# A change to a kernel

A Trainium2 kernel in raw Bass. Each change is traced through the code before it is run; then its result is given, and at the end why.

## The inputs

From the reference program:

~~~python
kernel_name = 'mk_adj_preln_d2_adj_r2_e2e5a5'
~~~

The reference program's inputs, by name, type and shape:

~~~text
x: float32 [32, 256, 128]
adj: float32 [256, 256]
L0_gnn_W1: float32 [128, 128]
L0_gnn_b1: float32 [128]
L0_gnn_W2: float32 [128, 128]
L0_gnn_b2: float32 [128]
L1_gnn_Wg0: float32 [128, 128]
L1_gnn_bg0: float32 [128]
L1_gnn_Wg1: float32 [128, 128]
L1_gnn_bg1: float32 [128]
L1_gnn_Wih: float32 [4, 512, 128]
L1_gnn_Whh: float32 [4, 512, 128]
L1_gnn_bih: float32 [4, 512]
L1_gnn_bhh: float32 [4, 512]
~~~

## The kernel

This version passes the check below. Parts that the changes do not touch are left out, as marked.

~~~python
from contextlib import ExitStack
import concourse.bass as bass
from concourse import mybir
F32 = mybir.dt.float32
BF16 = mybir.dt.bfloat16
ALU = mybir.AluOpType
ACT = mybir.ActivationFunctionType
AX = mybir.AxisListType
P = 128
TINY = 1e-30
E2_MIN = 1e-20
BIG = 1e15
MINOR_MIN = 1e-25
EPS = 1e-5
N_SKIP = 4
GATE = {"i": 0, "f": 1, "g": 2, "o": 3}
def gnn_kernel(nc, x, adj, W1, b1, W2, b2, Wg0, bg0, Wg1, bg1, Wih, Whh, bih, bhh, out):
    BATCH, N, D = x.shape
    NB = N // P
    K = N - 1
    WIDE_STEPS = P - 1
    CH = 16
    STEPS = N // 2
    ROWS = P // 2
    LANES = N // ROWS
    NCH = STEPS // CH
    WIDTH = (64, 128, 64)
    PTS = max(WIDTH)
    FINE = PTS // LANES
    SPAN = 4.0
    SWEEPS = len(WIDTH)
    CUTS = N // 16 - 1
    PAIRS = BATCH // 2
    GROUPS = BATCH // 4
    SLOTS = 4
    PHASE = {p: [(p, t, None) for t in range(p)] for p in range(2, N_SKIP + 1)}
    PHASE[1] = [(1, 0, 0), (1, 0, 1)]
    SETS = PAIRS // SLOTS
    UNITS = []
# ... lines 40 to 44 left out
    NU = len(UNITS)
    W3 = N // 3
    SIX = ((W3 + 1) // 2, W3 // 2)
    assert D == P and NB == 2
    with ExitStack() as ctx:
        def sb(name, shape, dt=F32):
            return ctx.enter_context(nc.sbuf_tensor(name, shape, dt))
        def sem(name):
            return ctx.enter_context(nc.semaphore(name))
        bank = [ctx.enter_context(nc.psum_tensor(f"bank{i}", [P, 512], F32)) for i in range(8)]
# ... lines 55 to 60 left out
        X = sb("X", [P, NB, BATCH, D])
        H = sb("H", [P, NB, BATCH, D])
        O = sb("O", [P, NB, BATCH, D])
# ... lines 64 to 70 left out
        rowsum_T = sb("rowsum_T", [1, N])
        stats = sb("stats", [P, NB, BATCH, 6]); mv = sb("mv", [P, NB, BATCH, 2]); rstd = sb("rstd", [P, NB, BATCH])
        stats2 = sb("stats2", [P, NB, BATCH, 6]); mv2 = sb("mv2", [P, NB, BATCH, 2]); rstd2 = sb("rstd2", [P, NB, BATCH])
        A = sb("A", [P, NB, N]); V = sb("V", [P, NB, N]); tmp = sb("tmp", [P, NB, N])
        deg = sb("deg", [P, 2]); rs = sb("rs", [P, 2]); dg = sb("dg", [P, 2]); dinv = sb("dinv", [P, 2]); pos = sb("pos", [P, 2])
# ... lines 76 to 85 left out
        RT = sb("RT", [P, NB, N]); MT = sb("MT", [P, NB, N]); Rm = sb("Rm", [P, NB, N])
# ... lines 87 to 99 left out
        cnt = sb("cnt", [P, LANES]); lo = sb("lo", [P, LANES]); junk3 = sb("junk3", [P, LANES, 64]); lamj = sb("lamj", [P, 2])
        dl4, q4, r4, gam, delta, aa, bb, zl, zr = (o_rows[:, i:j] for i, j in (
            (0, 4), (4, 8), (8, 12), (12, 14), (14, 16), (16, 18), (18, 20), (20, 22), (22, 24)))
        gmin = sb("gmin", [P, 2]); z = sb("z", [P, 2, N]); ssq = sb("ssq", [P, 2]); zn = sb("zn", [P, 2]); rn = sb("rn", [P, 2])
        nn4 = o_rows[:, 12:16]
        SEGS = 4 * (N // CH)
        uv = o_rows[:, 16:25].rearrange("p r n -> p (r n)")[:, 0:SEGS * 2 * (CH + 2)].rearrange("p (c e i) -> p c e i", e=2, i=CH + 2)
        vt_flat, pm_flat = (m[:].rearrange("p b n -> p (b n)") for m in (VT, Pm))
        seg = vt_flat[:, 0:4 * SEGS].rearrange("p (c o e) -> p c o e", o=2, e=2)
        term1 = vt_flat[:, 4 * SEGS:8 * SEGS].rearrange("p (h c e) -> p h c e", h=2, e=2)
        term0 = pm_flat[:, 0:2 * SEGS].rearrange("p (c e) -> p c e", e=2)
        lead = pm_flat[:, 2 * SEGS:4 * SEGS].rearrange("p (q c e) -> p q c e", q=4, e=2)
        segm = pm_flat[:, 4 * SEGS:5 * SEGS]
        prod = sb("prod", [P, 4, 2, 2]); lmag = sb("lmag", [P, 4, 2]); lmax = sb("lmax", [P, 4])
        rec = Wl[:].rearrange("p i k g d -> p (i k g d)")[:, 2048:2048 + 4 * (N // CH) * (CH + 1)].rearrange("p (q c i) -> p q c i", q=4, i=CH + 1)
        nbs = drow
        Zk, U, UT = Gs, A, V
        cut = {n: sb(f"cut_{n}", [P, 2, CUTS]) for n in ("e", "sg", "t", "a", "b", "g", "ok", "st", "w")}
        b16 = sb("b16", [P, 2, 16]); b32 = sb("b32", [P, 2, 8]); b64 = sb("b64", [P, 2, 4]); b128 = sb("b128", [P, 2, 2])
        pick = sb("pick", [P, 2, 8]); sig = sb("sig", [P, 2]); s1 = sb("s1", [P, 2]); s2 = sb("s2", [P, 2])
        w_rows = Wl[:].rearrange("p i k g d -> p (i k g d)").rearrange("p (r n) -> p r n", n=512)
        aggs, hid = w_rows[:, 0:2], w_rows[:, 2:4]
        b2bc = sb("b2bc", [P, D]); bg0m = sb("bg0m", [P, NB, D]); bg1m = sb("bg1m", [P, N])
        bg1row = sb("bg1row", [1, D])
        third = Wl[:].rearrange("p i k g d -> p (i k g d)")[:, 0:2 * 3 * 2 * SLOTS * W3].rearrange("p (e t a w) -> p e t a w", e=2, t=3, a=2 * SLOTS)
        HT = O[:].rearrange("p b a d -> p (b a d)").rearrange("p (a n) -> p a n", n=N)
        h_rows = H[:].rearrange("p b a d -> p (b a d)").rearrange("p (r n) -> p r n", n=N)
        gates = h_rows[:, 0:4 * SLOTS].rearrange("p (q g) n -> p q g n", g=4)
        cell, hst, ig, tc = (h_rows[:, (4 + i) * SLOTS:(5 + i) * SLOTS] for i in range(4))
        S = {n: sem(n) for n in """x_in adj_in w_in b_in lw_in consts dve_link colsum deg_rdy root0 diag_rdy drow_rdy lap_rdy
            lt_rdy adjT_rdy adjT_cp wlt_ps wlt_cp biases
            x_ready xrow_act xrow_dve sigma_ready root_ready vrow_ready half_ready beta_ready g1_ready c_ready y_ready
            p_ready vel_ready half_upd t1_ready t0_ready low_upd y01_ready y0_ready sigt_ready pool_link ncv_ready pm_ready pvc_ready ncp_ready prow_ready dot_ready u_ready upd
            ln_stats ln_root ln_rstd ln_norm
            wy_act wy_pool wy_pe d_rows d_rdy poly_half sgn_ready chg_ready sweep_ps sweep_used ends_in ends_ps down_cp loc_in loc_ps sgn_carry
            z_norm z_root z_signed zt_ps zt_cp u_ps u_cp
            hT_ps hT_cp hw_ps hw_cp l0_agg l0_hids l1_y_ps l1_z_ps l0_o l0_os l0_y l0_x ln2_stats ln2_root ln2_norm ln2_relu
            l1_agg l1_aggs l1_y l1_ys l1_agg2 l1_agg2s l1_z l1_zs bgm_ps
            third_rdy gate_ps gate_act cell_rdy tanh_rdy h_rdy ig_rdy tr_ps out_add out_dma""".split()}
        block = ctx.enter_context(nc.Block())
        def halves(t):
            return t.rearrange("p (b n) -> p b n", b=NB)
        def window(c, p, t, part):
            if part is not None:
                return HT[:, 2 * c + part:2 * c + part + 1, :]
            if p == 2:
                return HT[:, 2 * c:2 * c + 2, t * P:(t + 1) * P]
            if p == 3:
                q = c % SLOTS
                return third[:, c // SLOTS % 2, t, 2 * q:2 * q + 2, :]
            o = (t % 2) * P
            return HT[:, 2 * c:2 * c + 2, o + t // 2:o + P:2]
        def sixth(rows, t, s):
            r, i = (3 * s + t) % 2, (3 * s + t) // 2
            return HT[:, rows, r * P + i:r * P + i + 3 * (SIX[s] - 1) + 1:3]
        def gate_at(p, q, i):
            n = 256 if p == 1 else 2 * (N // p)
            if p == 4:
                return bank[2 * q][:, n * i:n * (i + 1)]
            return bank[2 * q + i // 2][:, 256 * (i % 2):256 * (i % 2) + n]
        @block.sync
        def _(sp):
            sp.dma_start(adj_sb[:], adj.rearrange("(b p) n -> p b n", p=P)).then_inc(S["adj_in"], 16)
            xv = x.rearrange("a (p b) d -> p b a d", b=NB)
            for b in range(NB):
                sp.dma_start(X[:, b], xv[:, b]).then_inc(S["x_in"], 16)
            for t, w in ((W1s, W1), (W2s, W2), (Wg0s, Wg0), (Wg1s, Wg1)):
                sp.dma_start(t[:], w).then_inc(S["w_in"], 16)
            for i, w in enumerate((Wih, Whh)):
                sp.dma_start(Wl[:, i], w.rearrange("k (g p) d -> p k g d", p=P)).then_inc(S["lw_in"], 16)
            with nc.allow_non_contiguous_dma(reason="bias columns"):
                for i, w in enumerate((b1, bg1)):
                    sp.dma_start(bias_col[:, i:i + 1], w.rearrange("(p o) -> p o", o=1)).then_inc(S["b_in"], 16)
# ... lines 173 to 177 left out
            ov = out.rearrange("a (p b) d -> p b a d", b=NB)
            for c in range(PAIRS):
                sp.wait_ge(S["out_add"], c + 1)
                for b in range(NB):
                    sp.dma_start(ov[:, b, 2 * c:2 * c + 2], X[:, b, 2 * c:2 * c + 2]).then_inc(S["out_dma"], 16)
            sp.wait_ge(S["out_dma"], 16 * NB * PAIRS)
        @block.gpsimd
        def _(pool):
            g = nc.gpsimd
            for t, val in ((ident, 0.0), (ones, 1.0), (below, 1.0)):
# ... lines 188 to 208 left out
            for k in range(K):
# ... lines 210 to 230 left out
                pool.wait_ge(S["pvc_ready"], k + 1)
                g.tensor_tensor(t1[:, b0:2, 0], t0[:, b0:2, 0], pvc[:, b0:2], ALU.subtract).then_inc(S["t1_ready"], 1)
            def wy(i):
                act, me = S["wy_act"], S["wy_pool"]
                if i == 0:
# ... lines 236 to 238 left out
                    ins.then_inc(me, 1)
                elif i == 1:
                    pool.wait_ge(act, 2)
                    g.affine_select(out=Pm[:], in_=Gs[:], compare_op=ALU.is_gt, fill=0.0, base=0,
                                    pattern=[[-P, NB], [1, N]], channel_multiplier=-1).then_inc(me, 1)
                elif i == 2:
                    pool.wait_ge(act, 4)
                    g.tensor_tensor(RT[:], ident[:], PmT[:], ALU.subtract).then_inc(me, 1)
                    g.tensor_tensor(MT[:], ident[:], PmT[:], ALU.add).then_inc(me, 1)
                elif i < 17 and i % 2 == 1:
                    r = (i - 3) // 2
                    pool.wait_ge(act, 5 + 3 * r)
                    g.tensor_tensor(IP[:], ident[:], Pm[:], ALU.add).then_inc(me, 1)
                elif i == 18:
                    pool.wait_ge(act, 27)
                    g.tensor_tensor(Yn[:], Yn[:], ident[:], ALU.add).then_inc(me, 1)
                    pool.wait_ge(me, 12)
                    g.tensor_tensor(Yn[:], Yn[:], ident[:], ALU.add).then_inc(me, 1)
                elif i == 21:
                    pool.wait_ge(act, 30)
                    g.tensor_tensor(QTp[:].rearrange("p b (r i) -> p b i r", r=2), QT[:].rearrange("p b (i r) -> p b i r", r=2),
# ... lines 260 to 273 left out
        def _(act):
            a = nc.scalar.activation
            act.wait_ge(S["adjT_rdy"], 1)
            for j in range(NB):
                a(adjT[:, j].rearrange("p (r b i) -> p b i r", r=2, b=NB), bank[6][:, j * N:(j + 1) * N].rearrange("p (b i r) -> p b i r", b=NB, r=2),
                  ACT.Copy).then_inc(S["adjT_cp"], 1)
            act.wait_ge(S["deg_rdy"], 1)
            a(sq[:], deg[:], ACT.Sqrt).then_inc(S["root0"], 1)
            for k in range(K):
# ... lines 283 to 287 left out
                a(root[:], sigma[:], ACT.Sqrt).then_inc(S["root_ready"], 1)
                a(vrow[:, c0:N], bank[3][:, c0:N], ACT.Copy).then_inc(S["vrow_ready"], 1)
                if k == P + 64:
                    act.wait_ge(S["ln_stats"], 1)
                    a(rstd[:], mv[:, :, :, 1], ACT.Sqrt).then_inc(S["ln_root"], 1)
            act.wait_ge(S["c_ready"], K)
            a(sc[:], cc[:], ACT.Sqrt).then_inc(S["wy_act"], 1)
            def evac(dst, src, scale=1.0):
                a(dst[:], halves(bank[src][:]), ACT.Copy, scale=scale).then_inc(S["wy_act"], 1)
            def wy(i):
                if 1 <= i <= 21:
                    act.wait_ge(S["wy_pe"], i)
                if i == 1:
                    evac(Gs, 1); evac(VT, 2)
                elif i == 2:
                    evac(PmT, 1)
                elif 3 <= i <= 16:
                    if i % 2 == 1:
                        act.wait_ge(S["wy_pool"], 4 + (i - 3) // 2)
                        evac(Pm, 1); evac(PmT, 2)
                    else:
                        evac(RT, 3)
                elif i == 17:
                    evac(Rm, 1)
                elif i == 18:
                    evac(Yn, 2, -1.0)
                elif i == 19:
                    evac(RT, 1)
                elif i == 20:
                    evac(RVT, 2)
                elif i == 21:
                    evac(QT, 1, -1.0)
            for s in range(SWEEPS):
                w = WIDTH[s]
                for c in range(NCH):
                    u = s * NCH + c
                    for h in range(2):
                        act.wait_ge(S["poly_half"], 2 * u + h + 1)
                        if u:
                            act.wait_ge(S["chg_ready"], 2 * u + h - 1)
                        o = 8 * h
                        a(sgn[:, o + 1:o + 9, 0:w], poly[:, o + 2:o + 10, 0:w], ACT.Sign).then_inc(S["sgn_ready"], 1)
                    act.wait_ge(S["chg_ready"], 2 * u + 1)
                    if c + 1 < NCH:
                        a(sgn[:, 0, 0:w], poly[:, CH + 1, 0:w], ACT.Sign).then_inc(S["sgn_carry"], 1)
                    else:
                        a(sgn[:, 0], unit_row, ACT.Sign).then_inc(S["sgn_carry"], 1)
                    if 1 <= u <= 21:
                        wy(u)
                    if 22 <= u < 24:
                        for q in range(4):
                            act.wait_ge(S["wlt_ps"], 4 * (u - 22) + q + 1)
                            a(WlT[:, u - 22, q], bank[4 + q % 2][:].rearrange("p (g d) -> p g d", g=4), ACT.Copy).then_inc(S["wlt_cp"], 1)
                act.wait_ge(S["ends_ps"], s + 1)
                a(down[:, :, 0:w], bank[6][:, 0:2 * w].rearrange("p (i w) -> p i w", w=w), ACT.Copy).then_inc(S["down_cp"], 1)
            for c in range(PAIRS + 1):
                if c < PAIRS:
                    act.wait_ge(S["hT_ps"], c + 1)
                    if c >= 2:
                        act.wait_ge(S["hw_ps"], c - 1)
                    a(aggs[:, c % 2], bank[2 + c % 2][:], ACT.Relu).then_inc(S["hT_cp"], 1)
                if c >= 1:
                    e = c - 1
                    act.wait_ge(S["hw_ps"], e + 1)
                    a(H[:, :, 2 * e:2 * e + 2].rearrange("p b a d -> p a b d"), bank[4 + e % 2][:].rearrange("p (a b d) -> p a b d", a=2, b=NB),
                      ACT.Copy).then_inc(S["hw_cp"], 1)
            act.wait_ge(S["z_norm"], 1)
            a(zn[:], ssq[:], ACT.Sqrt).then_inc(S["z_root"], 1)
            act.wait_ge(S["zt_ps"], 1)
            a(Zk[:], halves(bank[1][:]), ACT.Copy).then_inc(S["zt_cp"], 1)
            act.wait_ge(S["u_ps"], 1)
            a(U[:], halves(bank[2][:]), ACT.Copy).then_inc(S["u_cp"], 1)
            act.wait_ge(S["u_ps"], 2)
            a(UT[:], halves(bank[3][:]), ACT.Copy).then_inc(S["u_cp"], 1)
            for c in range(PAIRS + 5):
                if c < PAIRS:
                    act.wait_ge(S["l0_agg"], c + 1)
                    if c >= 2:
                        act.wait_ge(S["l0_o"], c - 1)
                    a(hid[:, c % 2], bank[c % 2][:], ACT.Relu, bias=bias_col[:, 0:1]).then_inc(S["l0_hids"], 1)
                if c >= 4 and c % 2 == 0 and (c - 4) // 2 < GROUPS:
                    gr = (c - 4) // 2
                    act.wait_ge(S["ln2_stats"], gr + 1)
                    a(rstd2[:, :, 4 * gr:4 * gr + 4], mv2[:, :, 4 * gr:4 * gr + 4, 1], ACT.Sqrt).then_inc(S["ln2_root"], 1)
                if c >= 6 and c % 2 == 0:
                    gr = (c - 6) // 2
                    for e in (2 * gr, 2 * gr + 1):
                        act.wait_ge(S["ln2_norm"], e + 1)
                        a(H[:, :, 2 * e:2 * e + 2], H[:, :, 2 * e:2 * e + 2], ACT.Relu).then_inc(S["ln2_relu"], 1)
            for c in range(PAIRS):
                act.wait_ge(S["l1_agg"], c + 1)
                a(aggs[:, c % 2], bank[c % 2][:], ACT.Copy).then_inc(S["l1_aggs"], 1)
                act.wait_ge(S["l1_ys"], c + 1)
                a(H[:, :, 2 * c:2 * c + 2], H[:, :, 2 * c:2 * c + 2], ACT.Relu).then_inc(S["l1_y"], 1)
            for c in range(PAIRS):
                act.wait_ge(S["l1_agg2"], c + 1)
                a(aggs[:, c % 2], bank[4 + c % 2][:], ACT.Copy).then_inc(S["l1_agg2s"], 1)
                act.wait_ge(S["l1_zs"], c + 1)
                v = HT[:, 2 * c:2 * c + 2]
                a(v, v, ACT.Relu).then_inc(S["l1_z"], 1)
            for u in range(NU + 1):
                if u < NU:
# ... lines 390 to 394 left out
                    for gt, fn in (("f", ACT.Sigmoid), ("i", ACT.Sigmoid), ("g", ACT.Tanh), ("o", ACT.Sigmoid)):
                        if gt == "f" and t == 0:
                            continue
                        i = GATE[gt]
                        ins = a(gates[:, q, i, 0:n], gate_at(p, q, i), fn, bias=gate_b[:, p - 1, i:i + 1])
                    ins.then_inc(S["gate_act"], 1)
                if u:
# ... lines 402 to 406 left out
        def _(pe):
            mm = nc.tensor.matmul
            idf = ident[:, 0, 0:P]
            def mm256(dst, L, R):
                for m in range(NB):
                    for b in range(NB):
                        last = mm(bank[dst][:, m * N:(m + 1) * N], L[:, b, m * P:(m + 1) * P], R[:, b, :], start=(b == 0), stop=(b == 1))
                return last
            def tr256(dst, src):
                for b in range(NB):
                    for j in range(NB):
                        last = nc.tensor.transpose(bank[dst][:, j * N + b * P:j * N + (b + 1) * P], src[:, b, j * P:(j + 1) * P], idf)
                return last
# ... lines 420 to 455 left out
            last.then_inc(S["d_rdy"], 1)
            def wy(i):
                act, pool, me = S["wy_act"], S["wy_pool"], S["wy_pe"]
                if i == 1:
                    pe.wait_ge(pool, 1)
                    mm256(1, Vh, Vh)
                    tr256(2, Vh).then_inc(me, 1)
                elif i == 2:
                    pe.wait_ge(act, 3)
                    pe.wait_ge(pool, 2)
                    tr256(1, Pm).then_inc(me, 1)
                elif i <= 16:
                    r = (i - 3) // 2
                    if i % 2 == 1:
# ... lines 470 to 472 left out
                    else:
                        pe.wait_ge(act, 6 + 3 * r)
                        pe.wait_ge(pool, 5 + r)
                        mm256(3, IP, RT).then_inc(me, 1)
                elif i == 17:
                    pe.wait_ge(act, 25)
                    tr256(1, RT).then_inc(me, 1)
                elif i == 18:
                    pe.wait_ge(act, 26)
                    mm256(2, MT, Rm).then_inc(me, 1)
                elif i == 19:
                    pe.wait_ge(pool, 13)
                    mm256(1, Yn, RT).then_inc(me, 1)
                elif i == 20:
                    pe.wait_ge(act, 28)
                    mm256(2, RT, VT).then_inc(me, 1)
                elif i == 21:
                    pe.wait_ge(act, 29)
                    mm256(1, RVT, VT).then_inc(me, 1)
            for s in range(SWEEPS):
                w = WIDTH[s]
                for c in range(NCH):
                    u = s * NCH + c
                    if 1 <= u <= 21:
                        wy(u)
                    if 22 <= u < 24:
                        for q in range(4):
                            if u == 22 and q == 0:
                                pe.wait_ge(S["lw_in"], 32)
                            m = 4 * (u - 22) + q
                            if m >= 2:
                                pe.wait_ge(S["wlt_cp"], m - 1)
                            for gt in range(4):
                                last = nc.tensor.transpose(bank[4 + q % 2][:, gt * P:(gt + 1) * P], Wl[:, u - 22, q, gt], idf)
                            last.then_inc(S["wlt_ps"], 1)
                    if c == 0 and s:
                        pe.wait_ge(S["sweep_used"], s)
                    for h in range(2):
                        pe.wait_ge(S["chg_ready"], 2 * u + h + 1)
                        n = 512 // w
                        for o in range(8 * h, 8 * h + 8, n):
                            last = mm(bank[0][:], fold[:].rearrange("p a r -> p (a r)"), chg[:, o:o + n, 0:w], start=(c == 0 and o == 0), stop=(c == NCH - 1 and o == 16 - n))
                        last.then_inc(S["sweep_ps"], 1)
                pe.wait_ge(S["ends_in"], s + 1)
                for o in range(2):
                    last = mm(bank[6 + o][:, 0:2 * w], sel[:, o].rearrange("p a r -> p (a r)"), poly[:, 0:2, 0:w], start=True, stop=True)
                last.then_inc(S["ends_ps"], 1)
                if s == 0:
                    pe.wait_ge(S["loc_in"], 1)
                    for j in range(LANES):
                        mm(bank[7][:, j * P:j * P + w + 1], ind0[0:ROWS, j * P:(j + 1) * P], shift_sum[0:ROWS, 0:w + 1], start=True, stop=True)
                        last = mm(bank[7][:, j * P + w + 1:j * P + w + 2], ind1[0:ROWS, j * P:(j + 1) * P], ones[0:ROWS, 0:1], start=True, stop=True)
                    last.then_inc(S["loc_ps"], 1)
            pe.wait_ge(S["ln_norm"], NB * BATCH)
            pe.wait_ge(S["wy_act"], 30)
            pe.wait_ge(S["wlt_cp"], 8)
            pe.wait_ge(S["w_in"], 64)
            for c in range(PAIRS + 1):
                if c < PAIRS:
                    if c >= 2:
                        pe.wait_ge(S["hT_cp"], c - 1)
                    for j in range(4):
                        last = nc.tensor.transpose(bank[2 + c % 2][:, j * P:(j + 1) * P], H[:, j % 2, 2 * c + j // 2, :], idf)
                    last.then_inc(S["hT_ps"], 1)
                if c >= 1:
                    e = c - 1
                    pe.wait_ge(S["hT_cp"], e + 1)
                    if e >= 2:
                        pe.wait_ge(S["hw_cp"], e - 1)
                    for j in range(4):
                        last = mm(bank[4 + e % 2][:, j * P:(j + 1) * P], aggs[:, e % 2, j * P:(j + 1) * P], W1s[:], start=True, stop=True)
                    last.then_inc(S["hw_ps"], 1)
            pe.wait_ge(S["hw_cp"], PAIRS)
            pe.wait_ge(S["w_in"], 64)
            pe.wait_ge(S["b_in"], 16 * 7)
            pe.wait_ge(S["down_cp"], SWEEPS)
            mm(bank[6][:, 0:D], ones[0:1, :], bias_row[:, 0, :], start=True, stop=True)
            for b in range(NB):
                last = mm(bank[6][0:1, N:2 * N], ones[:, 0:1], adjT[:, b, :], start=(b == 0), stop=(b == 1))
            last.then_inc(S["bgm_ps"], 1)
            pe.wait_ge(S["biases"], 2)
            for b in range(NB):
                mm(bank[5][:, b * P:(b + 1) * P], rowsum_T[:, b * P:(b + 1) * P], bias_row[:, 1, :], start=True, stop=True)
            mm(bank[5][:, N:2 * N], bg1row[:], rowsum_T[:], start=True, stop=True).then_inc(S["bgm_ps"], 1)
            pe.wait_ge(S["z_signed"], 1)
            for j in range(2):
                for b in range(NB):
                    last = nc.tensor.transpose(bank[1][:, b * N + j * P:b * N + (j + 1) * P], z[:, j, b * P:(b + 1) * P], idf)
            last.then_inc(S["zt_ps"], 1)
            pe.wait_ge(S["zt_cp"], 1)
            pe.wait_ge(S["wy_pool"], 14)
            mm256(2, QTp, Zk).then_inc(S["u_ps"], 1)
            mm256(3, Zk, QTp).then_inc(S["u_ps"], 1)
            def aggregate(dst, c, M):
                for a_ in range(2):
                    for b in range(NB):
                        last = mm(bank[dst][:, a_ * N:(a_ + 1) * N], H[:, b, 2 * c + a_, :], M[:, b, :], start=(b == 0), stop=(b == 1))
                return last
            pe.wait_ge(S["u_cp"], 1)
            pe.wait_ge(S["biases"], 3)
            for c in range(PAIRS + 2):
                if c < PAIRS:
                    if c >= 2:
                        pe.wait_ge(S["l0_hids"], c - 1)
                    aggregate(c % 2, c, U).then_inc(S["l0_agg"], 1)
                if 1 <= c <= PAIRS:
                    e = c - 1
                    pe.wait_ge(S["l0_hids"], e + 1)
# ... lines 581 to 585 left out
                if c >= 3 and c % 2:
# ... lines 587 to 589 left out
                    for b in range(NB):
# ... lines 591 to 595 left out
                        last.then_inc(S["l0_x"], 1)
            for c in range(PAIRS + 1):
                if c < PAIRS:
                    pe.wait_ge(S["ln2_relu"], c + 1)
                    if c >= 2:
                        pe.wait_ge(S["l1_aggs"], c - 1)
                    aggregate(c % 2, c, adjT).then_inc(S["l1_agg"], 1)
                if c >= 1:
# ... lines 604 to 607 left out
                    for j in range(4):
                        last = mm(bank[2 + e % 2][:, j * P:(j + 1) * P], aggs[:, e % 2, j * P:(j + 1) * P], Wg0s[:], start=True, stop=True)
                    last.then_inc(S["l1_y_ps"], 1)
            for c in range(PAIRS + 1):
                if c < PAIRS:
                    pe.wait_ge(S["l1_y"], c + 1)
                    if c >= 2:
                        pe.wait_ge(S["l1_agg2s"], c - 1)
                    aggregate(4 + c % 2, c, adjT).then_inc(S["l1_agg2"], 1)
                if c >= 1:
                    e = c - 1
                    pe.wait_ge(S["l1_agg2s"], e + 1)
                    if e >= 2:
                        pe.wait_ge(S["l1_zs"], e - 1)
                    mm(bank[6 + e % 2][:], Wg1s[:], aggs[:, e % 2], start=True, stop=True).then_inc(S["l1_z_ps"], 1)
            def give_back(c, dst):
                for a_ in range(2):
                    for b in range(NB):
                        last = nc.tensor.transpose(bank[dst][:, (b * 2 + a_) * P:(b * 2 + a_ + 1) * P], HT[:, 2 * c + a_, b * P:(b + 1) * P], idf)
                last.then_inc(S["tr_ps"], 1)
            pe.wait_ge(S["wlt_cp"], 8)
            for u, (gr, (p, t, part), q) in enumerate(UNITS):
                c = SLOTS * gr + q
                n = 256 if p == 1 else 2 * (N // p)
                if u < SLOTS:
                    pe.wait_ge(S["l1_z"], PAIRS)
                else:
                    pe.wait_ge(S["gate_act"], u + 1 - SLOTS)
# ... lines 636 to 651 left out
            for q in range(SLOTS):
                c = PAIRS - SLOTS + q
                pe.wait_ge(S["h_rdy"], NU - SLOTS + 1 + q)
                pe.wait_ge(S["out_add"], c - SLOTS + 1)
                give_back(c, 2 * q + 1)
        @block.vector
        def _(dve):
            v = nc.vector
            n_link = [0]
            def link(ins):
                n_link[0] += 1
                ins.then_inc(S["dve_link"], 1)
                dve.wait_ge(S["dve_link"], n_link[0])
            def mark(ins):
                n_link[0] += 1
                return ins.then_inc(S["dve_link"], 1)
            tt, ts, stt = v.tensor_tensor, v.tensor_scalar, v.scalar_tensor_tensor
            dve.wait_ge(S["adj_in"], 16)
            dve.wait_ge(S["consts"], 5)
            link(v.tensor_reduce(rs[:], adj_sb[:], AX.X, ALU.add))
            link(tt(tmp[:], adj_sb[:], ident[:], ALU.mult))
            link(v.tensor_reduce(dg[:], tmp[:], AX.X, ALU.add))
            link(tt(rs[:], rs[:], dg[:], ALU.subtract))
            dve.wait_ge(S["colsum"], 1)
            link(tt(deg[:], rs[:], bank[0][:, 0:2], ALU.add))
# ... lines 677 to 679 left out
            dve.wait_ge(S["root0"], 1)
            link(v.reciprocal(dinv[:], sq[:]))
            link(tt(dinv[:], dinv[:], pos[:], ALU.mult))
            for b in range(NB):
                ins = ts(tmp[:, b], ident[:, b], dinv[:, b:b + 1], None, ALU.mult)
            ins.then_inc(S["diag_rdy"], 1)
            dve.wait_ge(S["drow_rdy"], 1)
            link(v.tensor_copy(drow[:], bank[1][:, 0:N]))
            for b in range(NB):
                link(stt(out=A[:, b], in0=ident[:, b], scalar=rs[:, b:b + 1], in1=adj_sb[:, b], op0=ALU.mult, op1=ALU.subtract))
                ins = stt(out=A[:, b], in0=A[:, b], scalar=dinv[:, b:b + 1], in1=drow[:], op0=ALU.mult, op1=ALU.mult)
            ins.then_inc(S["lap_rdy"], 1)
            dve.wait_ge(S["lt_rdy"], 1)
            link(tt(A[:], A[:], halves(bank[2][:]), ALU.add))
            ts(A[:], A[:], 0.5, None, ALU.mult).then_inc(S["half_upd"], 1)
            dve.wait_ge(S["half_upd"], 1)
            dve.wait_ge(S["consts"], 20)
            NORM_AT = P
            def norm1(k, h):
                n = 2 * (k - NORM_AT) + h
                b, i = divmod(n % (NB * BATCH), BATCH)
                if n < 0:
                    return
                if n == 0:
                    dve.wait_ge(S["x_in"], 32)
                if n < 64:
                    v.bn_stats(stats[:, b, i, :], X[:, b, i, :])
                elif n < 128:
                    ins = v.bn_aggr(mv[:, b, i, :], stats[:, b, i, :])
                    if n == 127:
                        link(ins)
                        ts(mv[:, :, :, 1], mv[:, :, :, 1], EPS, None, ALU.add).then_inc(S["ln_stats"], 1)
                elif n == 134:
                    dve.wait_ge(S["ln_root"], 1)
                    v.reciprocal(stats[:, :, :, 0], rstd[:]).then_inc(S["ln_rstd"], 1)
                elif 140 <= n < 204:
                    b, i = divmod(n - 140, BATCH)
                    if n == 140:
                        dve.wait_ge(S["ln_rstd"], 1)
                    ts(H[:, b, i], X[:, b, i], mv[:, b, i, 0:1], stats[:, b, i, 0:1], ALU.subtract, ALU.mult).then_inc(S["ln_norm"], 1)
            tt(xcol[:], A[:, :, 0:1], below[:, :, 0:1], ALU.mult).then_inc(S["x_ready"], 1)
            for k in range(K):
                c0 = k + 1
                b0 = 0 if k < P - 1 else 1
                bl = range(b0, 2)
                xr = bank[4]
                nb, c, vrow = negbeta[:, k:k + 1], cc[:, k:k + 1], vrow2[:, k % 2]
                norm1(k, 0)
                dve.wait_ge(S["xrow_dve"], k + 1)
                ts(half[:], xr[:, c0:c0 + 1], 0.0, 0.5, ALU.is_ge, ALU.subtract).then_inc(S["half_ready"], 1)
                if k:
                    dve.wait_ge(S["upd"], k)
                for b in bl:
                    e = P if b == 0 else N
                    ins = v.tensor_tensor_reduce(out=junk2[:, b, c0:e], in0=A[:, b, c0:e], in1=xr[:, c0:e], scale=1.0, scalar=0.0,
                                                 op0=ALU.mult, op1=ALU.add, accum_out=y[:, b:b + 1])
                    ins.then_inc(S["y_ready"], 1)
                    if b == (1 if k < WIDE_STEPS else b0):
                        dve.wait_ge(S["root_ready"], k + 1)
                        dve.wait_ge(S["half_ready"], k + 1)
                        ts(nb, root[:], half[:], 2.0, ALU.mult, ALU.mult).then_inc(S["beta_ready"], 1)
                if b0 == 0:
                    dve.wait_ge(S["y_ready"], 2 * k + 1)
                    dve.wait_ge(S["y01_ready"], k + 1)
                    stt(out=y[:, 0:1], in0=bank[6][:, 0:1], scalar=below[:, 0, k:k + 1], in1=y[:, 0:1], op0=ALU.mult, op1=ALU.add).then_inc(S["y0_ready"], 1)
                dve.wait_ge(S["beta_ready"], k + 1)
                if b0 == 0:
                    dve.wait_ge(S["sigt_ready"], k + 1)
                    stt(out=g1[:], in0=xr[:, c0:c0 + 1], scalar=nb, in1=sigt[:], op0=ALU.mult, op1=ALU.add).then_inc(S["g1_ready"], 1)
                    dve.wait_ge(S["y0_ready"], k + 1)
                dve.wait_ge(S["y_ready"], k + 1 + min(k + 1, P - 1))
                stt(out=pcol[:, b0:2, :], in0=A[:, b0:2, c0:c0 + 1], scalar=nb, in1=y[:, b0:2].unsqueeze(2), op0=ALU.mult, op1=ALU.add).then_inc(S["p_ready"], 1)
                if b0 == 1:
                    dve.wait_ge(S["sigt_ready"], k + 1)
                    stt(out=g1[:], in0=xr[:, c0:c0 + 1], scalar=nb, in1=sigt[:], op0=ALU.mult, op1=ALU.add).then_inc(S["g1_ready"], 1)
                dve.wait_ge(S["g1_ready"], k + 1)
                v.reciprocal(c, g1[:]).then_inc(S["c_ready"], 1)
                dve.wait_ge(S["vrow_ready"], k + 1)
                tt(vrow[:, c0:c0 + 1], vrow[:, c0:c0 + 1], nb, ALU.add).then_inc(S["vel_ready"], 1)
                norm1(k, 1)
                dve.wait_ge(S["c_ready"], k + 1)
                ts(ncp[:, b0:2], pcol[:, b0:2, 0], c, -1.0, ALU.mult, ALU.mult).then_inc(S["ncp_ready"], 1)
# ... lines 762 to 764 left out
                if b0 == 0:
                    dve.wait_ge(S["ncp_ready"], k + 1)
                    dve.wait_ge(S["t0_ready"], k + 1)
                    stt(out=A[:, 1, c0:N], in0=vrow[:, c0:N], scalar=ncp[:, 1:2], in1=A[:, 1, c0:N], op0=ALU.mult, op1=ALU.add).then_inc(S["half_upd"], 1)
                dve.wait_ge(S["prow_ready"], k + 1)
                v.tensor_tensor_reduce(out=junk2[:, 2, c0:N], in0=bank[5][:, c0:N], in1=vrow[:, c0:N], scale=c, scalar=0.0,
                                       op0=ALU.mult, op1=ALU.add, accum_out=dot[:]).then_inc(S["dot_ready"], 1)
                dve.wait_ge(S["ncv_ready"], 2 * k + 1)
                tt(ncvm[:, b0:2], ncv[:, b0:2], below[:, b0:2, c0], ALU.mult).then_inc(S["ncv_ready"], 1)
                dve.wait_ge(S["dot_ready"], k + 1)
                stt(out=urow[:, c0:N], in0=vrow[:, c0:N], scalar=dot[:], in1=bank[5][:, c0:N], op0=ALU.mult, op1=ALU.subtract, reverse1=True).then_inc(S["u_ready"], 1)
                dve.wait_ge(S["u_ready"], k + 1)
                dve.wait_ge(S["ncv_ready"], 2 * k + 2)
                dve.wait_ge(S["t1_ready"], k + 1)
                if k + 1 < K:
                    stt(out=xcol[:, b0:2, 0], in0=ncvm[:, b0:2], scalar=urow[:, c0:c0 + 1], in1=t1[:, b0:2, 0], op0=ALU.mult, op1=ALU.add).then_inc(S["x_ready"], 1)
                dve.wait_ge(S["ncp_ready"], k + 1)
                for b in ((0,) if b0 == 0 else (1,)):
                    e = P if b == 0 else N
                    stt(out=A[:, b, c0:e], in0=vrow[:, c0:e], scalar=ncp[:, b:b + 1], in1=A[:, b, c0:e], op0=ALU.mult, op1=ALU.add).then_inc(S["half_upd"], 1)
                for b in reversed(bl):
                    e = P if b == 0 else N
                    dve.wait_ge(S["half_upd"], k + 3 + min(k, P - 1) - b if b0 == 0 else k + 1 + P)
                    ins = stt(out=A[:, b, c0:e], in0=urow[:, c0:e], scalar=ncv[:, b:b + 1], in1=A[:, b, c0:e], op0=ALU.mult, op1=ALU.add)
                    if b0 == 0 and b == 1:
                        ins.then_inc(S["low_upd"], 1)
# ... lines 791 to 794 left out
            tt(tmp[:], A[:], ident[:], ALU.mult).then_inc(S["d_rows"], 1)
            stt(out=ne2[:, 1:N + 1], in0=negbeta[:], scalar=-1.0, in1=negbeta[:], op0=ALU.mult, op1=ALU.mult)
            v.memset(ne2[:, 0:1], 0.0)
            link(stt(out=off[:], in0=negbeta[:], scalar=-1.0, in1=negbeta[:], op0=ALU.mult, op1=ALU.max))
            link(ts(ne2[:, 1:N], ne2[:, 1:N], -E2_MIN, None, ALU.min))
            dve.wait_ge(S["d_rdy"], 1)
            link(v.tensor_copy(dbc[:], bank[5][:, 0:N]))
            link(tt(gh[:], dbc[:], off[:], ALU.add))
            link(tt(gl[:], dbc[:], off[:], ALU.subtract))
            link(tt(gh[:, 1:N], gh[:, 1:N], off[:, 0:N - 1], ALU.add))
            link(tt(gl[:, 1:N], gl[:, 1:N], off[:, 0:N - 1], ALU.subtract))
            link(v.tensor_reduce(bnd[:, 0:1], gh[:], AX.X, ALU.max))
            link(v.tensor_reduce(bnd[:, 1:2], gl[:], AX.X, ALU.min))
            link(tt(bnd[:, 2:3], bnd[:, 0:1], bnd[:, 1:2], ALU.subtract))
            link(ts(bnd[:, 2:3], bnd[:, 2:3], 1e-6, None, ALU.max))
            link(ts(bnd[:, 2:3], bnd[:, 2:3], 1.0 / SPAN, None, ALU.mult))
            link(v.reciprocal(bnd[:, 7:8], bnd[:, 2:3]))
            link(ts(bnd[:, 3:4], bnd[:, 1:2], bnd[:, 7:8], -0.005 * SPAN, ALU.mult, ALU.add))
            link(v.memset(bnd[:, 4:5], 1.01 * SPAN / (ROWS * WIDTH[0])))
            step = bnd[:, 4:5]
            link(stt(out=bnd[:, 5:6], in0=bnd[:, 1:2], scalar=-1.0, in1=bnd[:, 0:1], op0=ALU.mult, op1=ALU.max))
            link(ts(bnd[:, 5:6], bnd[:, 5:6], bnd[:, 7:8], 8 * 2.0 ** -24, ALU.mult, ALU.mult))
            v.tensor_copy(dbh[0:ROWS], dbc[0:ROWS, 0:STEPS])
# ... lines 818 to 822 left out
            link(ts(e2mid[:], ne2[:, STEPS:STEPS + 1], bnd[:, 7:8], bnd[:, 7:8], ALU.mult, ALU.mult))
            def changes(n, w):
                dve.wait_ge(S["sgn_ready"], n + 1)
                if n % 2 == 0 and n:
                    dve.wait_ge(S["sgn_carry"], n // 2)
                if n >= 2:
                    dve.wait_ge(S["sweep_ps"], n - 1)
                o = 8 * (n % 2)
                tt(chg[:, o:o + 8, 0:w], sgn[:, o + 1:o + 9, 0:w], sgn[:, o:o + 8, 0:w], ALU.mult).then_inc(S["chg_ready"], 1)
            for s in range(SWEEPS):
# ... lines 833 to 844 left out
                for c in range(NCH):
                    u = s * NCH + c
                    for i in range(CH):
# ... lines 848 to 852 left out
                        if i % 8 == 4 and (c or i > 8):
                            changes(2 * u + i // 8 - 1, w)
                        link(stt(out=pa[:, 0:w], in0=lam[:, 0:w], scalar=dbh[:, k:k + 1], in1=poly[:, i + 1, 0:w], op0=ALU.subtract, op1=ALU.mult))
                        ins = stt(out=poly[:, i + 2, 0:w], in0=poly[:, i, 0:w], scalar=neh[:, k:k + 1], in1=pa[:, 0:w], op0=ALU.mult, op1=ALU.add)
                        if i % 8 < 7:
# ... lines 858 to 891 left out
                if s == 0:
# ... lines 893 to 895 left out
                    link(ts(ind0, tau, shift_sum[:, 0:1], None, ALU.is_gt))
                    tt(ind0, ind0, ind1, ALU.subtract).then_inc(S["loc_in"], 1)
                    dve.wait_ge(S["loc_ps"], 1)
                    for j in range(LANES):
# ... lines 900 to 927 left out
            dseg, nseg = (m.rearrange("p q (c i) -> p (q c) i", i=CH) for m in (dl4, nn4))
            def wide(m, i):
                return m[:, :, i:i + 1].to_broadcast([P, SEGS, 2])
            tt(term1[:, 0], wide(nseg, 0), uv[:, :, :, 0], ALU.mult)
# ... lines 932 to 1045 left out
            ins.then_inc(S["z_signed"], 1)
            def norm2(gr):
                dve.wait_ge(S["ln2_root"], gr + 1)
                link(v.reciprocal(stats2[:, :, 4 * gr:4 * gr + 4, 0], rstd2[:, :, 4 * gr:4 * gr + 4]))
                for i in range(4 * gr, 4 * gr + 4):
                    for b in range(NB):
                        ins = ts(H[:, b, i], X[:, b, i], mv2[:, b, i, 0:1], stats2[:, b, i, 0:1], ALU.subtract, ALU.mult)
                    if i % 2:
                        ins.then_inc(S["ln2_norm"], 1)
# ... lines 1055 to 1083 left out
            for e in range(PAIRS):
                dve.wait_ge(S["l1_z_ps"], e + 1)
                tt(HT[:, 2 * e:2 * e + 2, :], bank[6 + e % 2][:].rearrange("p (a n) -> p a n", a=2),
                   bg1m[:].unsqueeze(1).to_broadcast([P, 2, N]), ALU.add).then_inc(S["l1_zs"], 1)
            def hidden(w):
                gr, (p, t, part), q = UNITS[w]
                n = 256 if p == 1 else 2 * (N // p)
# ... lines 1091 to 1103 left out
                else:
                    tt(hst[:, q, 0:n], og, th, ALU.mult).then_inc(S["h_rdy"], 1)
            def residual(c, src):
                dve.wait_ge(S["tr_ps"], c + 1)
                xs = X[:, :, 2 * c:2 * c + 2, :]
                tt(xs, xs, bank[src][:].rearrange("p (b a d) -> p b a d", a=2, b=NB), ALU.add).then_inc(S["out_add"], 1)
# ... lines 1110 to 1130 left out
_INS = ['x', 'adj', 'L0_gnn_W1', 'L0_gnn_b1', 'L0_gnn_W2', 'L0_gnn_b2', 'L1_gnn_Wg0', 'L1_gnn_bg0', 'L1_gnn_Wg1', 'L1_gnn_bg1',
        'L1_gnn_Wih', 'L1_gnn_Whh', 'L1_gnn_bih', 'L1_gnn_bhh']
def kernel(**inputs):
# ... lines 1134 to 1138 left out
    for name in _INS:
        a = np.ascontiguousarray(inputs[name])
        arrays[f"in_{name}"] = a
        args.append(nc.dram_tensor(f"in_{name}", a.shape, mybir.dt.from_np(a.dtype), kind="ExternalInput").ap())
    args.append(nc.dram_tensor("out_0", inputs["x"].shape, F32, kind="ExternalOutput").ap())
# ... lines 1144 to 1147 left out
~~~

## The check

Each version is built for the chip and then run in the instruction-level simulator with its race detector on. The run must end, and the outputs must be finite and agree with the reference within bounds. A version can fail by a data race, a semaphore race, a deadlock, NaN or inf, wrong values, a read of memory that it has not written, or a refusal by the build. The simulator fills memory that was never written with NaN and refuses most reads of bytes that still belong to an earlier tile.

## Change 1, to the kernel above

~~~diff
--- before.py
+++ after.py
@@ -130,7 +130,7 @@
             lt_rdy adjT_rdy adjT_cp wlt_ps wlt_cp biases
             x_ready xrow_act xrow_dve sigma_ready root_ready vrow_ready half_ready beta_ready g1_ready c_ready y_ready
             p_ready vel_ready half_upd t1_ready t0_ready low_upd y01_ready y0_ready sigt_ready pool_link ncv_ready pm_ready pvc_ready ncp_ready prow_ready dot_ready u_ready upd
-            ln_stats ln_root ln_rstd ln_norm
+            ln_stats ln_root ln_rstd ln_norm ln_shift
             wy_act wy_pool wy_pe d_rows d_rdy poly_half sgn_ready chg_ready sweep_ps sweep_used ends_in ends_ps down_cp loc_in loc_ps sgn_carry
             z_norm z_root z_signed zt_ps zt_cp u_ps u_cp
             hT_ps hT_cp hw_ps hw_cp l0_agg l0_hids l1_y_ps l1_z_ps l0_o l0_os l0_y l0_x ln2_stats ln2_root ln2_norm ln2_relu
@@ -340,12 +340,22 @@
                             a(WlT[:, u - 22, q], bank[4 + q % 2][:].rearrange("p (g d) -> p g d", g=4), ACT.Copy).then_inc(S["wlt_cp"], 1)
                 act.wait_ge(S["ends_ps"], s + 1)
                 a(down[:, :, 0:w], bank[6][:, 0:2 * w].rearrange("p (i w) -> p i w", w=w), ACT.Copy).then_inc(S["down_cp"], 1)
+            act.wait_ge(S["ln_shift"], 1)
+            def norm1(c):
+                for i in (2 * c, 2 * c + 1):
+                    for b in range(NB):
+                        ins = a(H[:, b, i], X[:, b, i], ACT.Relu, scale=rstd[:, b, i:i + 1], bias=mv[:, b, i, 0:1])
+                ins.then_inc(S["ln_norm"], 1)
+            norm1(0)
+            norm1(1)
             for c in range(PAIRS + 1):
+                if c + 2 < PAIRS:
+                    norm1(c + 2)
                 if c < PAIRS:
                     act.wait_ge(S["hT_ps"], c + 1)
                     if c >= 2:
                         act.wait_ge(S["hw_ps"], c - 1)
-                    a(aggs[:, c % 2], bank[2 + c % 2][:], ACT.Relu).then_inc(S["hT_cp"], 1)
+                    a(aggs[:, c % 2], bank[2 + c % 2][:], ACT.Copy).then_inc(S["hT_cp"], 1)
                 if c >= 1:
                     e = c - 1
                     act.wait_ge(S["hw_ps"], e + 1)
@@ -523,7 +533,6 @@
                         mm(bank[7][:, j * P:j * P + w + 1], ind0[0:ROWS, j * P:(j + 1) * P], shift_sum[0:ROWS, 0:w + 1], start=True, stop=True)
                         last = mm(bank[7][:, j * P + w + 1:j * P + w + 2], ind1[0:ROWS, j * P:(j + 1) * P], ones[0:ROWS, 0:1], start=True, stop=True)
                     last.then_inc(S["loc_ps"], 1)
-            pe.wait_ge(S["ln_norm"], NB * BATCH)
             pe.wait_ge(S["wy_act"], 30)
             pe.wait_ge(S["wlt_cp"], 8)
             pe.wait_ge(S["w_in"], 64)
@@ -531,6 +540,7 @@
                 if c < PAIRS:
                     if c >= 2:
                         pe.wait_ge(S["hT_cp"], c - 1)
+                    pe.wait_ge(S["ln_norm"], c + 1)
                     for j in range(4):
                         last = nc.tensor.transpose(bank[2 + c % 2][:, j * P:(j + 1) * P], H[:, j % 2, 2 * c + j // 2, :], idf)
                     last.then_inc(S["hT_ps"], 1)
@@ -710,6 +720,11 @@
                         link(ins)
                         ts(mv[:, :, :, 1], mv[:, :, :, 1], EPS, None, ALU.add).then_inc(S["ln_stats"], 1)
                 elif n == 134:
+                    dve.wait_ge(S["ln_root"], 1)
+                    v.reciprocal(rstd[:], rstd[:]).then_inc(S["ln_rstd"], 1)
+                elif n == 138:
+                    dve.wait_ge(S["ln_rstd"], 1)
+                    stt(out=mv[:, :, :, 0], in0=mv[:, :, :, 0], scalar=-1.0, in1=rstd[:], op0=ALU.mult, op1=ALU.mult).then_inc(S["ln_shift"], 1)
                     dve.wait_ge(S["ln_root"], 1)
                     v.reciprocal(stats[:, :, :, 0], rstd[:]).then_inc(S["ln_rstd"], 1)
                 elif 140 <= n < 204:
~~~

### Trace

1. The diff, in order.
 - Semaphore list: adds `ln_shift`.
 - ScalarE, after the sweeps: waits `ln_shift` >= 1 and defines `norm1(c)`, which makes four activations `H <- Relu(rstd*X + mv0)` per pair and one `ln_norm` increment. It calls `norm1(0)`, `norm1(1)`, then `norm1(c + 2)` in the loop.
 - The copy from `bank[2 + c % 2]` to `aggs` changes from Relu to Copy.
 - TensorE: `pe.wait_ge(S["ln_norm"], NB * BATCH)` goes, and `pe.wait_ge(S["ln_norm"], c + 1)` appears before each group of four transposes of `H`.
 - VectorE `norm1`, n == 134: now an in-place reciprocal of `rstd`, incrementing `ln_rstd`. A new n == 138 branch writes `mv[..., 0]` and increments `ln_shift`. The two context lines that follow, a wait on `ln_root` and `v.reciprocal(stats[:, :, :, 0], rstd[:])` with `ln_rstd`, now sit in that branch. The branch `elif 140 <= n < 204` stays.

2. New semaphore. Roughly 110 names are in the list, below the 256 per core that the Trainium skill's overview gives. `ln_shift` has one incrementer (n == 138) and one waiter (ScalarE, value 1). Since k = 128 + 69 = 197 is below K = 255, the branch is reached, and the wait can be met. No hang from it.

3. Operands of the new ScalarE instruction. `scale=rstd[:, b, i:i + 1]` and `bias=mv[:, b, i, 0:1]` are [128, 1] fp32 operands in SBUF. The Trainium skill's ScalarE page allows per-partition pointers for both, computed as func(scale*in + bias). With rstd = 1/sqrt(var+eps) and mv0 = -mean*rstd, this is Relu((x-mean)*rstd). Relu before a transpose equals Relu after it, so moving Relu from the `aggs` copy is consistent in value.

4. Statistics chain on VectorE. At n = 127 `ln_stats` is raised. At k = 192 ScalarE writes `rstd` with the square root and raises `ln_root`. At n = 134 (k = 195) VectorE waits `ln_root` and inverts `rstd` in place, `ln_rstd` = 1. At n = 138 (k = 197) it waits `ln_rstd` >= 1, then the multiply by -1 and by `rstd` reads the inverted values. ScalarE's write of `rstd` is ordered by `ln_root`. This part closes by `dve.wait_ge(S["ln_rstd"], 1)`.

5. Rest of the n == 138 branch. `stats[:, :, :, 0]` gets the reciprocal of the already inverted `rstd`, which is sqrt(var+eps), and `ln_rstd` goes to 2. At n == 140 (k = 198) the wait is only for 1, already met by the first increment. Is the new `stats` write protected? Between k = 197 and k = 198 VectorE issues later instructions and waits on their increments, for example `dve.wait_ge(S["half_ready"], k + 1)` for k = 197. VectorE's queue is strict FIFO and those waits come after the reciprocal in it, so the low threshold leaves no clear hole. Both increments come from the same engine.

6. Remaining normalisation on VectorE. For n = 140..203, that is k = 198 to 229, the line `ts(H[:, b, i], X[:, b, i], mv[:, b, i, 0:1], stats[:, b, i, 0:1], ALU.subtract, ALU.mult).then_inc(S["ln_norm"], 1)` still runs. It writes (x + mean*rstd)*sqrt(var+eps), which is not the layer norm, into all 64 slices of `H`. It raises `ln_norm` 64 times. These values are finite.

7. Do VectorE's and ScalarE's writes of `H` clash? ScalarE reaches its `norm1(0)` only after three sweeps, where it waits for `poly_half` and `chg_ready` raised by VectorE after the whole K loop. VectorE is FIFO, so its `H` writes precede those increments. The write after write is ordered, and ScalarE's values overwrite VectorE's. Hence the 64 VectorE increments also all precede the first ScalarE increment.

8. TensorE side. What does `pe.wait_ge(S["ln_norm"], c + 1)` now stand for? At c = 0 it needs 1. TensorE gets there after sweep s = 2, having waited on `chg_ready` up to its last half and `ends_in` >= 3. By then `ln_norm` already is 64 from step 6. The wait for 1 passes at once. At c = 1 it needs 2; in the middle it needs c + 1, and at the last trip with this wait, c = PAIRS - 1 = 15 (64 = NB*BATCH gives BATCH = 32), it needs 16. All are below 64. No trip waits for any ScalarE increment.

9. Does anything else order TensorE's first read with ScalarE's write? Timeline after the last sweep: TensorE raises `ends_ps` to 3 on the matmul, then waits `wy_act` >= 30, `wlt_cp` >= 8 and `w_in` >= 64. The first two are raised by ScalarE at u = 21 and u = 23, inside the sweeps, before `norm1(0)`. The third is a load. TensorE then issues `nc.tensor.transpose(bank[2 + c % 2][:, j * P:(j + 1) * P], H[:, j % 2, 2 * c + j // 2, :], idf)` for slices 0 and 1. ScalarE meanwhile waits `ends_ps` >= 3, copies `down`, and writes `H[:, b, 0]` and `H[:, b, 1]` in `norm1(0)`. Between that write and that read there is no edge in either direction: `hT_ps` is waited on only after `norm1(0)`, `norm1(1)` and `norm1(2)`. At c = 1 it is the same for slices 2 and 3. For c = 2 the wait `hT_cp` >= 1 comes after `norm1(2)` in ScalarE's order, so c >= 2 happens to be covered. The first two pairs are not.

10. Semaphore view. `ln_norm` is raised by two engines. Can a given wait be met by different increments? By step 7 the first 64 are always VectorE's, so thresholds 1 to 16 are met by fixed increments. The fault is a wait met by the wrong engine in every schedule, rather than one whose meeting increment varies.

11. Other neighbours. ScalarE's later write of `H[:, :, 2 * e:2 * e + 2]` from `bank[4 + e % 2]` follows `hw_ps`, raised after the transposes of pair e and the matmuls. `norm1(c + 2)` touches pairs not yet rewritten. For deadlock: ScalarE needs `hT_ps` 1, which TensorE raises without waiting on ScalarE in this loop. No cycle appears.

12. Weighing. Certain on every schedule: TensorE reads of `H` pairs 0 and 1 are unordered with ScalarE's writes of the same SBUF bytes. Wrong values follow as a consequence if the stale slices are read, but the race detector meets the unordered pair first. A semaphore report on the doubly raised `ln_norm` is the lesser alternative. The forecast is a data race on `H`, at the first transposes after the sweeps.

Verdict before the run: it fails with a data race (chance of passing: 3 in 100).

### Result

The version failed with a data race.

~~~text
RaceCondition: Single-core race (core 0)
WRITE(H) without proper synchronization with prior op READ(H) which is PE instruction #1516, but this WRITE is only synchronized with PE instructions through #1515.
Prior Instruction I-9790 :  PE Matmult wait:S[ln_norm]>=1 out=[dt.float32@bank2_set:[[512, 128], [1, 128]]] in=[dt.float32@ident_set:[[512, 128], [1, 128]], dt.float32@H_set:[[8192, 128], [1, 128]]] start_tensor_calc=True stop_tensor_calc=True is_transpose=True tile_size=(128, 128) tile_position=(0, 0) 
Current Instruction I-5841 : ACT Activation wait:S[ln_shift]>=1 out=[dt.float32@H_set:[[8192, 128], [1, 128]]] in=[dt.float32@X_set:[[8192, 128], [1, 128]], dt.float32@mv_set:[[128, 128], [1, 1]], dt.float32@rstd_set:[[64, 128], [1, 1]], 0] func=ActivationFunctionType.Relu 
~~~

## Trying a fix

Steps 6, 8 and 9 found it. The `ln_norm` >= 1 on PE I-9790 is met by leftover VectorE increments, so ACT I-5841, which waits only `ln_shift` >= 1, is unordered with PE #1516 on `H`. The repair leaves ScalarE as sole producer and counter, so VectorE's superseded lines go.

~~~diff
--- before.py
+++ after.py
@@ -726,11 +726,4 @@
                     dve.wait_ge(S["ln_rstd"], 1)
                     stt(out=mv[:, :, :, 0], in0=mv[:, :, :, 0], scalar=-1.0, in1=rstd[:], op0=ALU.mult, op1=ALU.mult).then_inc(S["ln_shift"], 1)
-                    dve.wait_ge(S["ln_root"], 1)
-                    v.reciprocal(stats[:, :, :, 0], rstd[:]).then_inc(S["ln_rstd"], 1)
-                elif 140 <= n < 204:
-                    b, i = divmod(n - 140, BATCH)
-                    if n == 140:
-                        dve.wait_ge(S["ln_rstd"], 1)
-                    ts(H[:, b, i], X[:, b, i], mv[:, b, i, 0:1], stats[:, b, i, 0:1], ALU.subtract, ALU.mult).then_inc(S["ln_norm"], 1)
             tt(xcol[:], A[:, :, 0:1], below[:, :, 0:1], ALU.mult).then_inc(S["x_ready"], 1)
             for k in range(K):
~~~

`ln_norm` now rises once per pair, 16 times, from ScalarE alone, so TensorE's wait for c + 1 follows all four activations of pair c. ScalarE runs `norm1(c + 2)` before needing `hT_ps` c + 1, so no cycle arises. `ln_shift` orders `mv` and `rstd` before the activations. The remaining risk is a left-out line that waits on `ln_norm` or reuses `mv` or `rstd` before the sweeps end; that looks unlikely. Chance of passing: 90 in 100.

The patched version passed the check.

The run confirms that dropping VectorE's `H` block ends the reported race. The patched version was not run on a chip. It cures the fault with no wait added, and gives up nothing that the change set out to do. Deleting the second `stats` reciprocal in the same patch was not tested alone. The forecast's doubt about left-out lines that wait on `ln_norm` or reuse `mv` or `rstd` did not show. The printed code shows no other place to mend.

## Why change 1 failed

A wait for at least a count is met once so many increments have arrived, whichever engine made them. When one engine's compute instructions alone raise the semaphore, the count names its writes; an earlier producer left in place takes that meaning away from every wait whose count its increments already meet.

Before the change, VectorE's block was the sole producer of `H` here, and the single wait for `NB * BATCH` covered all 64 of its increments before the first transpose.

On a chip the result could be wrong. The Trainium skill's overview page calls unsynced concurrent access a real hazard. TensorE could transpose VectorE's `(x + mean*rstd)*sqrt(var+eps)` with no Relu (not run).

The trace in hindsight. The forecast before the first run was right. Steps 8 and 9 decided it and hold: `ln_norm` stands at 64 before the wait for 1, and no other edge joins ScalarE's writes of pairs 0 and 1 of `H` to the transposes of those pairs.

Recounted: k = 195, 197 and 198 for n = 134, 138 and 140, n = 203 at k = 229, 64 increments, 16 pairs, `wy_act` 30 at u = 21.

Step 7 leans partly on left-out lines for `poly_half`, though the printed `chg_ready` increments carry the order. The failing run shows pair 0 only. Pair 1's race follows from the code and was not reported by itself.

The semaphore doubt of steps 10 and 12 was not reported, and the patched version has one raiser. The leftover reciprocal of step 5 is gone there too.

To carry over. When the work behind a counting semaphore moves to another engine and the waits become per item, list every remaining line that increments it and compute its value before the first new wait. A leftover producer can satisfy them all.
